# Transformer layer with grouped-query causal attention and 64 routed experts

A Trainium2 kernel in raw Bass, and a series of changes to it. Each change is traced through the code, then its result is given.

The kernel runs one transformer layer as consecutive stages: projection with rotary products, causal attention, output projection with routing, expert feed-forward, and combination of the chosen expert rows. Each stage programs the engines as separate instruction streams, and only counting semaphores order them: an instruction increments one with `then_inc`, and another engine waits with `wait_ge`. Operands are split into a HI and a LO half so that three sets of matmuls accumulate one product in PSUM. In `stage_project` each of the 20 heads passes through four blocks of 512 columns: matmul, `swap` on the scalar engine, `q_products` on the vector engine, `sum_products` on the Pool engine, then `q_hi_part`, `q_lo_part` and a store by SP. In `stage_attend` SP loads key, value and query chunks for each of four key heads and stores 32 output pairs per head.

## The inputs

The reference program's inputs, by name, type and shape:

~~~text
L0_attn_x: float32 [1, 2048, 512]
L0_attn_Wq: float32 [512, 2048]
L0_attn_bq: float32 [2048]
L0_attn_Wk: float32 [512, 512]
L0_attn_bk: float32 [512]
L0_attn_Wv: float32 [512, 512]
L0_attn_bv: float32 [512]
L0_attn_Wo: float32 [2048, 512]
L0_attn_bo: float32 [512]
L0_ffn_router_weight: float32 [64, 512]
L0_ffn_gate_up_proj: float32 [64, 512, 384]
L0_ffn_down_proj: float32 [64, 192, 512]
~~~

## The kernel

This version passes the check below. Parts that the changes do not touch are left out, as marked.

~~~python
from contextlib import ExitStack
import numpy as np
import concourse.bass as bass
from concourse import mybir
F32 = mybir.dt.float32
F32R = mybir.dt.float32r
BF16 = mybir.dt.bfloat16
I32 = mybir.dt.int32
U32 = mybir.dt.uint32
ALU = mybir.AluOpType
ACT = mybir.ActivationFunctionType
AX_X = mybir.AxisListType.X
P = 128
T = 2048
C = 512
H, HKV, HD = 16, 4, 128
G = H // HKV
E, TOPK, CAP = 64, 8, 256
I = 192
IT = I - P
NB = T // P
NC = C // P
NT = T // 512
EPS = 1e-5
MASKED = -1.0e30
HI, LO = 0, 1
SLOTS = E * CAP
CH = CAP // P
WO_EARLY = 12
# ... lines 30 to 38 left out
def stage_project(nc, passed, x, wqk, wv, bv, cos, sin, ident_d, qk_d, v_d):
    NH = H + HKV
    with ExitStack() as ctx:
        def sb(name, shape, dt=F32):
            return ctx.enter_context(nc.sbuf_tensor("p1_" + name, shape, dt))
        def ps(name, shape):
            return ctx.enter_context(nc.psum_tensor("p1_" + name, shape, F32))
        def sem(name):
            return ctx.enter_context(nc.semaphore("p1_" + name))
# ... lines 48 to 83 left out
        def _(sp):
# ... lines 85 to 89 left out
            def load_x(tb, k):
                sp.wait_ge(xt_done, tb - 1)
                sp.dma_start(xraw[k][:], x[bass.ds(tb * P, P), :]).then_inc(x_in[k], 16)
            def store_v(tb, k):
                sp.wait_ge(v_lo, tb + 1)
# ... lines 95 to 106 left out
            for tb in range(NB - 4, NB):
                store_v(tb, tb % 2)
            def head_step(i, first, last=False):
                for k in range(2):
                    n = i * 2 + k
                    if not last:
                        sp.wait_ge(w_lo, n + 1)
                        sp.dma_start(w_raw[k][:], wqk[bass.ds(n + 2, 1)].rearrange("o p m -> (o p) m")
                                     ).then_inc(w_in[k], 16)
                    for t in range(NT):
                        sp.wait_ge(q_lo, n * NT + (t + 1))
                        sp.dma_start(qk_d[bass.ds(n, 1), :, t].rearrange("o p h t -> (o p) h t"),
                                     qout[k][:, t].bitcast(F32)).then_inc(q_out[k], 16)
# ... lines 120 to 122 left out
            for k in range(2):
                sp.wait_ge(v_out[k], 16 * (NB // 2))
                sp.wait_ge(q_out[k], 16 * NT * (NH // 2))
        @block.tensor
        def _(pe):
            def transposes(tb, k, i, early):
                pe.wait_ge(x_in[k], i * 16 + 16)
                if not early:
                    pe.wait_ge(xt_lo, tb - 1)
                for c in range(NC):
                    last = nc.tensor.transpose(pt[k][:, c, :], xraw[k][:, c * P:(c + 1) * P], ident[:])
                last.then_inc(xt_done, 1)
            def project_v(tb, k, early):
                pe.wait_ge(xt_lo, tb + 1)
                if not early:
                    pe.wait_ge(v_full, tb - 1)
                for n, (a, b) in enumerate(split3(xt[k], wv_s)):
                    for c in range(NC):
                        last = nc.tensor.matmul(pv[k][:], a[:, c, :], b[:, c * C:(c + 1) * C],
                                                start=(n == 0 and c == 0), stop=(n == 2 and c == NC - 1))
                last.then_inc(v_mm, 1)
            pe.wait_ge(ident_in, 16)
            transposes(0, 0, 0, True)
            pe.wait_ge(wv_lo, 1)
            transposes(1, 1, 0, True)
            project_v(0, 0, True)
            transposes(2, 0, 1, False)
            project_v(1, 1, True)
            with pe.Fori(1, NB // 2 - 1) as i:
                transposes(i * 2 + 1, 1, i, False)
                project_v(i * 2, 0, False)
                transposes(i * 2 + 2, 0, i + 1, False)
                project_v(i * 2 + 1, 1, False)
            transposes(NB - 1, 1, NB // 2 - 1, False)
            project_v(NB - 2, 0, False)
            project_v(NB - 1, 1, False)
            pe.wait_ge(hi_kept, NB)
            pe.wait_ge(lo_kept, NB)
            def head_step(i, first):
                for k in range(2):
                    n = i * 2 + k
                    pe.wait_ge(w_lo, n + 1)
                    for t in range(NT):
                        if not (first and k == 0):
                            pe.wait_ge(q_swap, n * NT + t - NT + 1)
                        for m, (a, b) in enumerate(split3(w_s[k], xT)):
                            for c in range(NC):
                                last = nc.tensor.matmul(pq[t][:], a[:, c * P:(c + 1) * P],
                                                        b[:, c, t * 512:(t + 1) * 512],
                                                        start=(m == 0 and c == 0), stop=(m == 2 and c == NC - 1))
                        last.then_inc(q_mm, 1)
            loop(pe, NH // 2, head_step)
        @block.scalar
        def _(act):
            act.wait_ge(wv_in, 32)
            nc.scalar.copy(wv_s[HI][:], wv_raw[:]).then_inc(wv_hi, 1)
            def x_hi(tb, k, early):
                act.wait_ge(xt_done, tb + 1)
                if not early:
                    act.wait_ge(v_mm, tb - 1)
                    act.wait_ge(hi_kept, tb - 1)
                    act.wait_ge(lo_kept, tb - 1)
                nc.scalar.copy(xt[k][HI][:], pt[k][:]).then_inc(xt_hi, 1)
            def v_hi_part(tb, k, i, early):
# ... lines 187 to 194 left out
                x_hi(2 + k, k, False)
                v_hi_part(k, k, 0, True)
            with act.Fori(1, NB // 2 - 1) as i:
                for k in range(2):
                    x_hi(i * 2 + (2 + k), k, False)
                    v_hi_part(i * 2 + k, k, i, False)
            for k in range(2):
                v_hi_part(NB - 2 + k, k, NB // 2 - 1, False)
            def weights_hi(n, k, i, early):
                act.wait_ge(w_in[k], i * 16 + 16)
                if not early:
                    act.wait_ge(q_mm, n * NT - NT)
                nc.scalar.copy(bias[k][:], w_raw[k][:, NC * P:])
                nc.scalar.copy(w_s[k][HI][:], w_raw[k][:, 0:NC * P]).then_inc(w_hi, 1)
            def swap(q, n, k, t, early):
                act.wait_ge(q_mm, q + 1)
                if not early:
                    act.wait_ge(q_prod, q - 1)
                half = HD // 2
                if t == 0:
                    act.wait_ge(w_hi, n + 1)
                nc.scalar.activation(qb[t % 2][:], pq[t][:], ACT.Identity, bias=bias[k][:])
                nc.scalar.activation(sw[t % 2][0:half, :], pq[t][half:P, :], ACT.Identity, bias=bias[k][half:P])
                nc.scalar.activation(sw[t % 2][half:P, :], pq[t][0:half, :], ACT.Identity, bias=bias[k][0:half]
                                     ).then_inc(q_swap, 1)
            def q_hi_part(q, k, t, i, early):
                act.wait_ge(q_rot, q + 1)
                if t == 0 and not early:
                    act.wait_ge(q_out[k], i * (16 * NT))
                nc.scalar.copy(qout[k][:, t, HI, :], qr[t][:]).then_inc(q_hi, 1)
            weights_hi(0, 0, 0, True)
            def head_step(i, first, last=False):
                for k in range(2):
                    n = i * 2 + k
                    for t in range(NT):
                        q = i * (2 * NT) + (k * NT + t)
                        swap(q, n, k, t, first and k == 0 and t < 2)
                        if t > 0:
                            q_hi_part(q - 1, k, t - 1, i, first)
                        elif k > 0:
                            q_hi_part(q - 1, 0, NT - 1, i, first)
                        elif not first:
                            q_hi_part(q - 1, 1, NT - 1, i, False)
                        if t == 0 and not (last and k == 1):
                            weights_hi(n + 1, 1 - k, i + k, first and k == 0)
            head_step(0, True)
            with act.Fori(1, NH // 2 - 1) as i:
                head_step(i, False)
            head_step(NH // 2 - 1, False, last=True)
            q_hi_part(NH * NT - 1, 1, NT - 1, NH // 2 - 1, False)
        @block.vector
        def _(dve):
            dve.wait_ge(wv_hi, 1)
            nc.vector.tensor_tensor(wv_s[LO][:], wv_raw[:], wv_s[HI][:].bitcast(F32), ALU.subtract
                                    ).then_inc(wv_lo, 1)
            def x_lo(tb, k):
                dve.wait_ge(xt_hi, tb + 1)
                nc.vector.tensor_tensor(xt[k][LO][:], pt[k][:], xt[k][HI][:].bitcast(F32), ALU.subtract
                                        ).then_inc(xt_lo, 1)
            def keep_lo(tb, k):
                dve.wait_ge(xt_lo, tb + 1)
                nc.vector.tensor_copy(xT[LO][:, :, bass.ds(tb * P, P)], xt[k][LO][:].bitcast(F32)).then_inc(lo_kept, 1)
            def v_bias(tb, k, early):
                dve.wait_ge(v_mm, tb + 1)
# ... lines 259 to 278 left out
            for k in range(2):
                v_bias(NB - 2 + k, k, False)
                v_lo_part(NB - 2 + k, k)
            def weights_lo(n, k):
                dve.wait_ge(w_hi, n + 1)
                nc.vector.tensor_tensor(w_s[k][LO][:], w_raw[k][:, 0:NC * P], w_s[k][HI][:].bitcast(F32), ALU.subtract
                                        ).then_inc(w_lo, 1)
            def q_products(q, t, early):
                dve.wait_ge(q_swap, q + 1)
                if not early:
                    dve.wait_ge(q_rot, q - 1)
                k, cols = t % 2, slice(t * 512, (t + 1) * 512)
                nc.vector.tensor_tensor(rc[k][:], qb[k][:], cosT[:, cols], ALU.mult)
                nc.vector.tensor_tensor(rs[k][:], sw[k][:], sinT[:, cols], ALU.mult).then_inc(q_prod, 1)
            def q_lo_part(q, k, t):
                dve.wait_ge(q_hi, q + 1)
                nc.vector.tensor_tensor(qout[k][:, t, LO, :], qr[t][:], qout[k][:, t, HI, :].bitcast(F32),
                                        ALU.subtract).then_inc(q_lo, 1)
            dve.wait_ge(const_in, 32)
            weights_lo(0, 0)
            def head_step(i, first, last=False):
                for k in range(2):
                    n = i * 2 + k
                    if not (last and k == 1):
                        weights_lo(n + 1, 1 - k)
                    for t in range(NT):
                        q_products(n * NT + t, t, first and k == 0 and t < 2)
                        if t > 0:
                            q_lo_part(n * NT + t - 1, k, t - 1)
                        elif k > 0:
                            q_lo_part(n * NT - 1, 0, NT - 1)
                        elif not first:
                            q_lo_part(n * NT - 1, 1, NT - 1)
            head_step(0, True)
            with dve.Fori(1, NH // 2 - 1) as i:
                head_step(i, False)
            head_step(NH // 2 - 1, False, last=True)
            q_lo_part(NH * NT - 1, 1, NT - 1)
        @block.gpsimd
        def _(pool):
            def keep_hi(i, first):
                for k in range(2):
                    wait_alone(pool, passed, xt_hi, i * 2 + (k + 1))
                    nc.gpsimd.tensor_copy(xT[HI][:, :, bass.ds((i * 2 + k) * P, P)], xt[k][HI][:].bitcast(F32)
                                          ).then_inc(hi_kept, 1)
            loop(pool, NB // 2, keep_hi)
            def sum_products(i, first):
                for k in range(2):
                    for t in range(NT):
                        q = i * (2 * NT) + (k * NT + t)
                        pool.wait_ge(q_prod, q + 1)
                        if not (first and k == 0):
                            pool.wait_ge(q_lo, q - (NT - 1))
                        nc.gpsimd.tensor_tensor(qr[t][:], rc[t % 2][:], rs[t % 2][:], ALU.add).then_inc(q_rot, 1)
            loop(pool, NH // 2, sum_products)
def stage_attend(nc, passed, ident_d, mask_d, qk_d, v_d, o_d, wo, wo_raw, wo_in):
    U = NB * G
# ... lines 336 to 339 left out
    SG = [0]
    TG = [0]
# ... lines 342 to 344 left out
    PAIRS = U // 2
    KEEP = 5
    LAG = 3
    WEIGH = LAG + 2
    OUT = WEIGH + 2
# ... lines 350 to 357 left out
    with ExitStack() as ctx:
        def sb(name, shape, dt=F32):
            return ctx.enter_context(nc.sbuf_tensor("p2_" + name, shape, dt))
        def ps(name, shape):
            return ctx.enter_context(nc.psum_tensor("p2_" + name, shape, F32))
        def sem(name):
            return ctx.enter_context(nc.semaphore("p2_" + name))
# ... lines 365 to 382 left out
        S = ps("S", [P, 2, 1024])
        TP = [ps(f"TP{k}", [P, 4, P]) for k in range(2)]
        O = [ps(f"O{k}", [P, 2, P]) for k in range(2)]
# ... lines 386 to 393 left out
        weighed, o_hi, o_lo = sem("weighed"), sem("o_hi"), sem("o_lo")
        o_out = [sem(f"o_out{k}") for k in range(2)]
        FREE = 2
        block = ctx.enter_context(nc.Block())
        def load_q(sp, j, tc):
            sp.dma_start(q[tc % 2][:].bitcast(F32), qk_d[bass.ds(j * G, G), :, tc]
                         .rearrange("g p h t -> p g h t")).then_inc(q_in[tc % 2], 16)
        def load_next(sp, j):
            sp.dma_start(k_next[:].bitcast(F32), qk_d[bass.ds(j + H, 1), :, 0].rearrange("o p h t -> (o p) h t")
                         ).then_inc(next_in, 16)
            sp.dma_start(v_next[:].bitcast(F32), v_d[0:4, bass.ds(j, 1)].rearrange("b o p h d -> (o p) b h d")
                         ).then_inc(next_in, 16)
        def load_k(sp, j):
            for c in range(1, NT):
                sp.dma_start(kT[:, c].bitcast(F32), qk_d[bass.ds(j + H, 1), :, c].rearrange("o p h t -> (o p) h t")
                             ).then_inc(k_in[c], 16)
        def load_v(sp, j):
            for c in range(1, NT):
                sp.dma_start(v[:, c * 4:(c + 1) * 4, :, :].bitcast(F32), v_d[c * 4:(c + 1) * 4, bass.ds(j, 1)]
                             .rearrange("b o p h d -> (o p) b h d")).then_inc(v_in[c], 16)
        def lagged(i, lag, first):
            u = i - lag
            return (u, 0) if u >= 0 else None if first else (u + U, 1)
        def steps(eng, step, tail):
            def body(j, first):
                for i in range(U):
                    step(j, i, first)
            loop(eng, HKV, body)
            for i in range(U, U + tail + 1):
                step(HKV - 1, i, False)
        @block.sync
        def _(sp):
            sp.dma_start(ident[:], ident_d).then_inc(const_in, 16)
            sp.dma_start(maskf[:], mask_d).then_inc(const_in, 16)
            load_next(sp, 0)
            load_q(sp, 0, 0)
            def store(j, p):
                b, g = blk(2 * p), 2 * p % G
                sp.wait_ge(o_lo, j * PAIRS + (p + 1 + FREE))
                sp.dma_start(o_d[b, :, bass.ds(j, 1), g:g + 2].rearrange("p o g h t -> p (o g) h t"),
                             oT[p % 2][:].bitcast(F32)).then_inc(o_out[p % 2], 16)
            def head(j, first=False, last=False):
                if not first:
                    sp.wait_ge(scored, j * SG[U])
                load_k(sp, j)
                load_q(sp, j, 1)
                if not first:
                    store(j - 1, PAIRS - 2)
                    sp.wait_ge(weighed, j * PAIRS + FREE)
                load_v(sp, j)
                if not first:
                    store(j - 1, PAIRS - 1)
                for p in range(PAIRS - 2):
                    store(j, p)
                    if p == 5 and not last:
                        sp.wait_ge(k_first, j + 1)
                        sp.wait_ge(v_first, j + 1)
                        load_next(sp, j + 1)
                    if p in (6, 14, 22):
                        tc = p // 8
                        sp.wait_ge(scored, j * SG[U] + SG[16 * tc + 16])
                        if tc < 2:
                            load_q(sp, j, tc + 2)
                        elif not last:
                            load_q(sp, j + 1, 0)
            head(0, first=True)
            with sp.Fori(1, HKV - 1) as j:
                head(j)
            sp.dma_start(wo_raw[:], wo[:, 0:WO_EARLY, :]).then_inc(wo_in, 16)
            head(HKV - 1, last=True)
            for p in (PAIRS - 2, PAIRS - 1):
                store(HKV - 1, p)
            for k in range(2):
                sp.wait_ge(o_out[k], HKV * (8 * PAIRS))
        @block.tensor
        def _(pe):
            def scores(j, u, a, first):
# ... lines 471 to 473 left out
                elif u % 16 == 0 and a == 0:
                    pe.wait_ge(k_in[tc], j * 16 + 16)
                if u % 16 == 0 and a == 0:
                    pe.wait_ge(q_in[tc % 2], j * 32 + (16 + 16 * (tc // 2)))
# ... lines 478 to 486 left out
                    if c0 + w == width(u):
                        mm = nc.tensor.matmul(S[:, s, width(u) - P - a * 1024:width(u) - a * 1024], identb[:],
                                              maskb[:], start=False, stop=True, skip_group_check=True)
                mm.then_inc(scored, 1)
            def turn(j, back, u, t):
                if t % 2 == 0:
                    pe.wait_ge(normed, j * SG[U] + (SG[u] + t // 2 + 1 - back * SG[U]))
                n = TG[u] + t
                pe.wait_ge(turn_lo, j * TG[U] + (n + 1 - back * TG[U]))
                for s in range(4 * t, min(4 * t + 4, blk(u) + 1)):
                    mm = nc.tensor.transpose(TP[n % 2][:, s % 4, :], prob[u % KEEP][:, s * P:(s + 1) * P], ident[:])
                mm.then_inc(turned, 1)
            def weigh(j, back, p, part):
                nb = blk(2 * p) + 1
                cut = (nb + 1) // 2
                if part == 0:
                    if p == 0:
                        pe.wait_ge(v_first, j + 1)
                    elif p % 8 == 0:
                        pe.wait_ge(v_in[p // 8], j * 16 + 16)
                    pe.wait_ge(turn_lo, j * TG[U] + (TG[2 * p + 2] + FREE - back * TG[U]))
                    pe.wait_ge(o_lo, j * PAIRS + (p + 1 - back * PAIRS))
                for s in (range(cut), range(cut, nb))[part]:
                    for n, (x, y) in enumerate(split3([v[:, s, h, :] for h in (HI, LO)],
                                                      [pT[p % 2][h][:, s, :, :] for h in (HI, LO)])):
                        mm = nc.tensor.matmul(O[p % 2][:], x, y, start=(s == 0 and n == 0),
                                              stop=(s == nb - 1 and n == 2))
                        if s == nb - 1 and n == 2:
                            mm.then_inc(weighed, 1)
                        elif p == PAIRS - 1 and s == cut - 1 and n == 2:
                            mm.then_inc(v_free, 1)
# ... lines 518 to 533 left out
        def _(act):
# ... lines 535 to 538 left out
            def exp(j, u, a):
# ... lines 540 to 545 left out
                nc.scalar.activation(prob[k][:, a * 1024:a * 1024 + w], S[:, score_group(u, a), 0:w], ACT.Exp,
                                     bias=top[:, k:k + 1], accum_out=rsum[:, k, a:a + 1]).then_inc(exped, 1)
            def p_hi(j, back, u, t):
                n, p = TG[u] + t, u // 2
                act.wait_ge(turned, j * TG[U] + (n + 1 - back * TG[U]))
                if u % 2 == 0 and t == 0:
                    act.wait_ge(weighed, j * PAIRS + (p + 1 - back * PAIRS))
                m = min(4, blk(u) + 1 - 4 * t)
                nc.scalar.copy(pT[p % 2][HI][:, 4 * t:4 * t + m, u % 2, :], TP[n % 2][:, 0:m, :]).then_inc(turn_hi, 1)
            def out_hi(j, back, p, first):
                act.wait_ge(weighed, j * PAIRS + (p + 1 + FREE - back * PAIRS))
                if not (first and p < 2):
                    act.wait_ge(o_out[p % 2], j * (8 * PAIRS) + (16 * (p // 2) - back * 8 * PAIRS))
                nc.scalar.copy(oT[p % 2][:, :, HI, :], O[p % 2][:]).then_inc(o_hi, 1)
            def step(j, i, first):
# ... lines 561 to 572 left out
        def _(dve):
            dve.sem_inc(turn_lo, FREE)
            dve.sem_inc(o_lo, FREE)
            def take_k(j):
                dve.wait_ge(next_in, j * 32 + 32)
                nc.vector.tensor_copy(kT[:, 0], k_next[:].bitcast(F32)).then_inc(k_first, 1)
            def take_v(j, first):
                if not first:
                    dve.wait_ge(v_free, j)
                nc.vector.tensor_copy(v[:, 0:4], v_next[:].bitcast(F32)).then_inc(v_first, 1)
            def row_max(j, u, a):
# ... lines 584 to 587 left out
                r = nc.vector.reduce_max(out[:, k:k + 1], S[:, score_group(u, a), 0:w], AX_X, negate=True)
                r.then_inc(max_part if a == 1 else max_ready, 1)
                if a == 1:
                    dve.wait_ge(max_part, j * (SG[U] - U) + (SG[u + 1] - u - 1))
                    nc.vector.tensor_tensor(nm[:, k:k + 1], nmax[:, k:k + 1], nmax1[:, k:k + 1], ALU.min
                                            ).then_inc(max_ready, 1)
            def recip(j, back, u):
                k = u % KEEP
                dve.wait_ge(exped, j * SG[U] + (SG[u + 1] - back * SG[U]))
                if ngrp(u) == 1:
                    nc.vector.reciprocal(inv[:, k:k + 1], rsum[:, k, 0:1]).then_inc(inv_ready, 1)
                else:
                    nc.vector.scalar_tensor_tensor(den[:, k:k + 1], rsum[:, k, 0:1], part[:, k:k + 1], rsum[:, k, 1:2],
                                                   ALU.mult, ALU.add).then_inc(den_ready, 1)
                    dve.wait_ge(den_ready, j * (SG[U] - U) + (SG[u + 1] - u - 1 - back * (SG[U] - U)))
                    nc.vector.reciprocal(inv[:, k:k + 1], den[:, k:k + 1]).then_inc(inv_ready, 1)
            def p_lo(j, back, u, t):
                n, p = TG[u] + t, u // 2
                dve.wait_ge(turn_hi, j * TG[U] + (n + 1 - back * TG[U]))
                m = min(4, blk(u) + 1 - 4 * t)
                nc.vector.tensor_tensor(pT[p % 2][LO][:, 4 * t:4 * t + m, u % 2, :], TP[n % 2][:, 0:m, :],
                                        pT[p % 2][HI][:, 4 * t:4 * t + m, u % 2, :].bitcast(F32), ALU.subtract
                                        ).then_inc(turn_lo, 1)
            def out_lo(j, back, p):
                dve.wait_ge(o_hi, j * PAIRS + (p + 1 - back * PAIRS))
                nc.vector.tensor_tensor(oT[p % 2][:, :, LO, :], O[p % 2][:], oT[p % 2][:, :, HI, :].bitcast(F32),
                                        ALU.subtract).then_inc(o_lo, 1)
# ... lines 615 to 634 left out
        def _(pool):
            def step(j, first):
                for u in range(U):
                    k = u % KEEP
                    wait_alone(pool, passed, inv_ready, j * U + (u + 1))
                    for a in range(ngrp(u)):
                        cols = slice(a * 1024, min(width(u), a * 1024 + 1024))
                        scale = part[:, k:k + 1] if a < ngrp(u) - 1 else 1.0
                        nc.gpsimd.tensor_scalar(prob[k][:, cols], prob[k][:, cols], inv[:, k:k + 1], scale,
                                                ALU.mult, ALU.mult).then_inc(normed, 1)
            loop(pool, HKV, step)
def stage_route(nc, passed, x, wo, bo, rw, ident_d, lower_d, o_d, x1_d, slot_d, comb, wcomb, wo_raw, wo_in):
    with ExitStack() as ctx:
        def sb(name, shape, dt=F32):
            return ctx.enter_context(nc.sbuf_tensor("p3_" + name, shape, dt))
        def ps(name, shape):
            return ctx.enter_context(nc.psum_tensor("p3_" + name, shape, F32))
        def sem(name):
            return ctx.enter_context(nc.semaphore("p3_" + name))
        PARTS = 4
# ... lines 655 to 703 left out
        def load_block(sp, b, k):
            sp.dma_start(ot[k][:].bitcast(F32), o_d[bass.ds(b, 1)].rearrange("o p j g h t -> (o p) (j g) h t")).then_inc(ot_in[k], 16)
            sp.dma_start(xr[k][:], x[bass.ds(b * P, P), :]).then_inc(xr_in[k], 16)
        @block.sync
        def _(sp):
            for k in range(2):
                load_block(sp, k, k)
            sp.dma_start(ident[:], ident_d).then_inc(const_in, 16)
            sp.dma_start(wo_last[:], wo[:, WO_EARLY:, :]).then_inc(wo_last_in, 16)
            sp.dma_start(lower[:], lower_d).then_inc(const_in, 16)
            sp.dma_start(bo_b[:], bo.partition_broadcast(P)).then_inc(const_in, 16)
            sp.dma_start(rwT[:], rw).then_inc(const_in, 16)
            sp.wait_ge(zeroed, 1)
            sp.dma_start(slot_d.rearrange("(p s) o -> p (s o)", p=P), zero[:]).then_inc(zeroed, 16)
            def step(i, last=False):
                for k in range(2):
                    b = i * 2 + k
                    if not last:
                        sp.wait_ge(projected, b + 1)
                        sp.wait_ge(biased, b + 1)
                        load_block(sp, b + 2, k)
                    sp.wait_ge(normed, b + 1)
                    sp.dma_start(x1_d[bass.ds(b * P, P), :], x1[k][:]).then_inc(x1_out[k], 16)
            with sp.Fori(0, NB // 2 - 1) as i:
                step(i)
            step(NB // 2 - 1, last=True)
            for k in range(2):
                sp.wait_ge(x1_out[k], 16 * (NB // 2))
        @block.tensor
        def _(pe):
            PART = H // PARTS
# ... lines 735 to 784 left out
        def _(act):
            act.wait_ge(wo_in, 16)
            for n in range(PARTS):
                part = slice(n * H // PARTS, (n + 1) * H // PARTS)
                if n == PARTS - 1:
                    act.wait_ge(wo_last_in, 16)
                nc.scalar.copy(wo_s[HI][:, part, :], wo_part(n)).then_inc(wo_hi, 1)
            def step(i, first):
                for k in range(2):
                    b = i * 2 + k
                    act.wait_ge(var_ready, b + 1)
                    nc.scalar.activation(sd[:], mv[:, 1:2], ACT.Sqrt, bias=eps[:]).then_inc(sd_ready, 1)
                    act.wait_ge(turned, b + 1)
                    if not (first and k == 0):
                        act.wait_ge(routed, b)
                    nc.scalar.copy(x1T[:], xtp[:]).then_inc(copied, 1)
                    act.wait_ge(topped, b + 1)
                    nc.scalar.activation(et[:], top[:], ACT.Exp, bias=ntop[:], accum_out=esum[:]).then_inc(exped, 1)
            loop(act, NB // 2, step)
        @block.vector
        def _(dve):
# ... lines 806 to 836 left out
            def choose(b):
# ... lines 838 to 840 left out
                link(nc.vector.max_index(topi[:], top[:], lg[:]))
                nc.vector.tensor_scalar(ntop[:], top[:, 0:1], -1.0, None, ALU.mult).then_inc(topped, 1)
                link(nc.vector.tensor_copy(topf[:], topi[:]))
                link(nc.vector.tensor_tensor(hot[:], iota_e[:].unsqueeze(1).to_broadcast([P, TOPK, E]),
# ... lines 845 to 881 left out
        def _(pool):
            nc.gpsimd.iota(iota_e[:], [[1, E]], base=0, channel_multiplier=0, allow_small_or_imprecise_dtypes=True)
            for k in range(2):
                nc.gpsimd.iota(tok[k][:], [[0, 1]], base=k * P, channel_multiplier=1).then_inc(iota_ready, 1)
            pool.wait_ge(const_in, 64)
            def residual(b, k, i, early):
                pool.wait_ge(xr_in[k], i * 16 + 16)
                if not early:
                    pool.wait_ge(normed, b - 1)
                nc.gpsimd.tensor_tensor(xb[k][:], xr[k][:], bo_b[:], ALU.add).then_inc(biased, 1)
            def scatter(b, k, i, early):
                if not early:
                    wait_alone(pool, passed, scattered[k], i * (16 * TOPK))
                    nc.gpsimd.tensor_scalar(tok[k][:], tok[k][:], float(2 * P), None, ALU.add).then_inc(tok_next, 1)
                    pool.wait_ge(tok_next, b - 1)
                wait_alone(pool, passed, placed, b + 1)
                for n in range(TOPK):
                    nc.gpsimd.indirect_dma_start(
                        out=slot_d, out_offset=bass.IndirectOffsetOnAxis(ap=slot_i[k][:, n:n + 1], axis=0),
                        in_=tok[k][:], in_offset=None, bounds_check=SLOTS - 1, oob_is_err=False
                    ).then_inc(scattered[k], 16)
            for k in range(2):
                residual(k, k, 0, True)
            pool.wait_ge(iota_ready, 2)
            pool.wait_ge(zeroed, 17)
            def step(i, first, last=False):
                for k in range(2):
                    b = i * 2 + k
                    if not last:
                        residual(b + 2, k, i + 1, False)
                    scatter(b, k, i, first)
            step(0, True)
            with pool.Fori(1, NB // 2 - 1) as i:
                step(i, False)
            step(NB // 2 - 1, False, last=True)
            for k in range(2):
                pool.wait_ge(scattered[k], NB // 2 * (16 * TOPK))
def stage_experts(nc, passed, gu, dn, ident_d, slot_d, x1_d, y_d):
    PAIRS = E // 2
    GU = 3 * P
    with ExitStack() as ctx:
        def sb(name, shape, dt=F32):
            return ctx.enter_context(nc.sbuf_tensor("p4_" + name, shape, dt))
        def ps(name, shape):
            return ctx.enter_context(nc.psum_tensor("p4_" + name, shape, F32))
        def sem(name):
            return ctx.enter_context(nc.semaphore("p4_" + name))
        WCOLS = NC * GU + C
# ... lines 930 to 961 left out
        GUC, DNC = slice(0, NC * GU), slice(NC * GU, WCOLS)
# ... lines 963 to 982 left out
        def _(sp):
# ... lines 984 to 992 left out
            def load_t(i):
                if not first(i):
                    sp.wait_ge(t_lo, i)
                sp.dma_start(t_raw[:], dn[bass.ds(i, 1)].rearrange("o p n -> (o p) n")).then_inc(t_in, 16)
            def step(i, k):
                e = i * 2 + k
                if exists(ahead(i, k, 5)[0]):
                    load_gu(*ahead(i, k, 5))
                for c, done in ((0, y_a), (1, y_b)):
                    sp.wait_ge(done, e + 1)
                    sp.dma_start(y_d[bass.ds(e * CAP + c * P, P), :], y[k][c][:]).then_inc(y_out[k][c], 16)
                if exists(i + 2):
                    load_dn(i + 2, k)
# ... lines 1006 to 1019 left out
            for k in range(2):
                for c in range(CH):
                    sp.wait_ge(y_out[k][c], 16 * PAIRS)
        @block.tensor
        def _(pe):
# ... lines 1025 to 1075 left out
        def _(act):
# ... lines 1077 to 1098 left out
            def silu(i, k):
# ... lines 1100 to 1104 left out
                nc.scalar.activation(sg[:], pgu[:, 0, :], ACT.Silu).then_inc(silued, 1)
                nc.scalar.activation(sgt[half, :], prest[other, :], ACT.Silu).then_inc(rest_silued, 1)
            def rows(i, k):
                act.wait_ge(downed, i * 2 + (k + 1))
# ... lines 1109 to 1128 left out
        def _(dve):
# ... lines 1130 to 1146 left out
            def gate(i, k):
# ... lines 1148 to 1153 left out
                dve.wait_ge(rest_silued, e + 1)
                nc.vector.tensor_tensor(h[half, 1, :], prest[half, :], sgt[half, :], ALU.mult).then_inc(h_rest, 1)
            def rows(i, k):
                dve.wait_ge(downed, i * 2 + (k + 1))
# ... lines 1158 to 1182 left out
        def _(pool):
            def gather(i, k):
                e = i * 2 + k
                if not first(i):
                    pool.wait_ge(turned, e * CH - CH)
                nc.gpsimd.tensor_copy(idx[k][:], tableT[:, bass.ds(e, 1), :].rearrange("p o c -> p (o c)")
                                      ).then_inc(idx_ready, 1)
                wait_alone(pool, passed, idx_ready, e + 1)
                for c in range(CH):
                    nc.gpsimd.indirect_dma_start(
                        out=xg[k][c][:], out_offset=None, in_=x1_d,
                        in_offset=bass.IndirectOffsetOnAxis(ap=idx[k][:, c:c + 1], axis=0)).then_inc(x_in[k][c], 16)
            def split_h(i, k):
                e = i * 2 + k
                if not (first(i) and k == 0):
                    pool.wait_ge(downed, e)
                pool.wait_ge(h_main, e + 1)
                wait_alone(pool, passed, h_rest, e + 1)
                nc.gpsimd.tensor_scalar(h_s[HI][:], h[:], 1.0, 1.0, ALU.mult, ALU.mult).then_inc(h_part, 1)
                wait_alone(pool, passed, h_part, e + 1)
                nc.gpsimd.tensor_tensor(h_s[LO][:], h[:], h_s[HI][:].bitcast(F32), ALU.subtract).then_inc(h_split, 1)
            def step(i, k):
                for f, n in ((split_h, 1), (gather, 4)):
                    if exists(ahead(i, k, n)[0]):
                        f(*ahead(i, k, n))
            pool.wait_ge(table_ready, 3)
            gather(0, 0)
            gather(0, 1)
            gather(1, 0)
            split_h(0, 0)
            gather(1, 1)
            steps(pool, step)
def stage_combine(nc, passed, x1_d, y_d, comb, wcomb, out):
    with ExitStack() as ctx:
        def sb(name, shape, dt=F32):
            return ctx.enter_context(nc.sbuf_tensor("p5_" + name, shape, dt))
        def sem(name):
            return ctx.enter_context(nc.semaphore("p5_" + name))
# ... lines 1221 to 1235 left out
        def _(sp):
            for k in range(2):
                sp.dma_start(x1[k][:], x1_d[k * P:(k + 1) * P, :]).then_inc(x1_in[k], 16)
            def step(i, last=False):
                for k in range(2):
                    b = i * 2 + k
                    if not last:
                        sp.wait_ge(summed, b + 1)
                        sp.dma_start(x1[k][:], x1_d[bass.ds((b + 2) * P, P), :]).then_inc(x1_in[k], 16)
                    sp.wait_ge(normed, b + 1)
                    sp.dma_start(out[bass.ds(b * P, P), :], res[k][:]).then_inc(res_out[k], 16)
            with sp.Fori(0, NB // 2 - 1) as i:
                step(i)
            step(NB // 2 - 1, last=True)
            for k in range(2):
                sp.wait_ge(res_out[k], 16 * (NB // 2))
        @block.gpsimd
        def _(pool):
            def step(i, first):
                for k in range(2):
                    b = i * 2 + k
                    if not first:
                        pool.wait_ge(summed, b - 1)
                    nc.gpsimd.tensor_copy(idx[k][:], comb[:, bass.ds(b, 1), :].rearrange("p o k -> p (o k)")
                                          ).then_inc(indexed, 1)
                    wait_alone(pool, passed, indexed, b + 1)
                    for n in range(TOPK):
                        nc.gpsimd.indirect_dma_start(
                            out=rows[k][n][:], out_offset=None, in_=y_d,
                            in_offset=bass.IndirectOffsetOnAxis(ap=idx[k][:, n:n + 1], axis=0)).then_inc(rows_in[k][n], 16)
            loop(pool, NB // 2, step)
        @block.vector
        def _(dve):
            nc.vector.memset(eps[:], EPS).then_inc(eps_ready, 1)
            STEPS = TOPK + 1
            def step(i, first):
                for k in range(2):
                    b = i * 2 + k
                    dve.wait_ge(x1_in[k], i * 16 + 16)
                    for n in range(TOPK):
                        dve.wait_ge(rows_in[k][n], i * 16 + 16)
                        src = x1[k] if n == 0 else acc[k][(n - 1) % 2]
                        ins = nc.vector.scalar_tensor_tensor(
                            acc[k][n % 2][:], rows[k][n][:], wcomb[:, bass.ds(b, 1), n:n + 1].rearrange("p o k -> p (o k)"),
                            src[:], ALU.mult, ALU.add)
                        ins.then_inc(chain if n < TOPK - 1 else summed, 1)
                        if n < TOPK - 1:
                            dve.wait_ge(chain, b * STEPS + n + 1)
                        else:
                            dve.wait_ge(summed, b + 1)
                    total = acc[k][(TOPK - 1) % 2]
                    nc.vector.bn_stats(st[:], total[:]).then_inc(chain, 1)
                    wait_alone(dve, passed, chain, b * STEPS + TOPK)
                    nc.vector.bn_aggr(mv[:], st[:]).then_inc(var_ready, 1)
                    dve.wait_ge(sd_ready, b + 1)
                    nc.vector.reciprocal(rstd[:], sd[:]).then_inc(chain, 1)
                    dve.wait_ge(chain, b * STEPS + TOPK + 1)
                    if not first:
                        dve.wait_ge(res_out[k], i * 16)
                    nc.vector.tensor_scalar(res[k][:], total[:], mv[:, 0:1], rstd[:], ALU.subtract, ALU.mult
                                            ).then_inc(normed, 1)
            loop(dve, NB // 2, step)
        @block.scalar
        def _(act):
            act.wait_ge(eps_ready, 1)
            def step(i, first):
                for k in range(2):
                    act.wait_ge(var_ready, i * 2 + k + 1)
                    nc.scalar.activation(sd[:], mv[:, 1:2], ACT.Sqrt, bias=eps[:]).then_inc(sd_ready, 1)
            loop(act, NB // 2, step)
def build(nc, x, wqk, wv, bv, cos, sin, ident, mask, lower, wo, bo, rw, gu, dn, out):
    qk_d = nc.dram_tensor("qk_scratch", [H + HKV, HD, NT, 2, 512], F32, kind="Internal").ap()
    v_d = nc.dram_tensor("v_scratch", [NB, HKV, P, 2, HD], F32, kind="Internal").ap()
    o_d = nc.dram_tensor("o_scratch", [NB, HD, HKV, G, 2, P], F32, kind="Internal").ap()
    x1_d = nc.dram_tensor("x1_scratch", [T, C], F32, kind="Internal").ap()
    slot_d = nc.dram_tensor("slot_scratch", [SLOTS, 1], I32, kind="Internal").ap()
    y_d = nc.dram_tensor("y_scratch", [SLOTS, C], F32, kind="Internal").ap()
    with ExitStack() as ctx:
        comb = ctx.enter_context(nc.sbuf_tensor("comb", [P, NB, TOPK], F32))
        wcomb = ctx.enter_context(nc.sbuf_tensor("wcomb", [P, NB, TOPK], F32))
        passed = ctx.enter_context(nc.semaphore("passed"))
        stage_project(nc, passed, x, wqk, wv, bv, cos, sin, ident, qk_d, v_d)
        with nc.sbuf_tensor("wo_raw", [P, WO_EARLY, C], F32) as wo_raw, nc.semaphore("wo_in") as wo_in:
# ... lines 1319 to 1351 left out
_ORDER = ["x", "wqk", "wv", "bv", "cos", "sin", "ident", "mask", "lower", "wo", "bo", "rw", "gu", "dn"]
_INS = ["L0_attn_x", "L0_attn_Wq", "L0_attn_bq", "L0_attn_Wk", "L0_attn_bk", "L0_attn_Wv", "L0_attn_bv", "L0_attn_Wo",
        "L0_attn_bo", "L0_ffn_router_weight", "L0_ffn_gate_up_proj", "L0_ffn_down_proj"]
def kernel(**inputs):
# ... lines 1356 to 1360 left out
    for name in _ORDER:
        a = np.ascontiguousarray(arrays[name])
        feed[f"in_{name}"] = a
        args.append(nc.dram_tensor(f"in_{name}", a.shape, mybir.dt.from_np(a.dtype), kind="ExternalInput").ap())
    out = nc.dram_tensor("out", [T, C], F32, kind="ExternalOutput").ap()
# ... lines 1366 to 1369 left out
~~~

## The check

Each version is built for the chip and then run in the instruction-level simulator with its race detector on. The run must end, and the outputs must be finite and agree with the reference within bounds. A version can fail by a data race (a PSUM bank conflict among them), a semaphore race, a deadlock, NaN or inf, wrong values, a read of memory that it has not written, or a refusal by the build. The simulator fills memory that was never written with NaN and refuses most reads of bytes that still belong to an earlier tile.

## Change 1, to the kernel above

~~~diff
--- before.py
+++ after.py
@@ -204,6 +204,7 @@
                 act.wait_ge(w_in[k], i * 16 + 16)
                 if not early:
                     act.wait_ge(q_mm, n * NT - NT)
+                    act.wait_ge(q_swap, n * NT - NT)
                 nc.scalar.copy(bias[k][:], w_raw[k][:, NC * P:])
                 nc.scalar.copy(w_s[k][HI][:], w_raw[k][:, 0:NC * P]).then_inc(w_hi, 1)
             def swap(q, n, k, t, early):
@@ -229,19 +230,20 @@
                     for t in range(NT):
                         q = i * (2 * NT) + (k * NT + t)
                         swap(q, n, k, t, first and k == 0 and t < 2)
-                        if t > 0:
-                            q_hi_part(q - 1, k, t - 1, i, first)
+                        if t >= 2:
+                            q_hi_part(q - 2, k, t - 2, i, first)
                         elif k > 0:
-                            q_hi_part(q - 1, 0, NT - 1, i, first)
+                            q_hi_part(q - 2, 0, t + NT - 2, i, first)
                         elif not first:
-                            q_hi_part(q - 1, 1, NT - 1, i, False)
+                            q_hi_part(q - 2, 1, t + NT - 2, i, False)
                         if t == 0 and not (last and k == 1):
                             weights_hi(n + 1, 1 - k, i + k, first and k == 0)
             head_step(0, True)
             with act.Fori(1, NH // 2 - 1) as i:
                 head_step(i, False)
             head_step(NH // 2 - 1, False, last=True)
-            q_hi_part(NH * NT - 1, 1, NT - 1, NH // 2 - 1, False)
+            for t in (NT - 2, NT - 1):
+                q_hi_part(NH * NT - NT + t, 1, t, NH // 2 - 1, False)
         @block.vector
         def _(dve):
             dve.wait_ge(wv_hi, 1)
@@ -299,16 +301,16 @@
             def head_step(i, first, last=False):
                 for k in range(2):
                     n = i * 2 + k
-                    if not (last and k == 1):
-                        weights_lo(n + 1, 1 - k)
                     for t in range(NT):
                         q_products(n * NT + t, t, first and k == 0 and t < 2)
-                        if t > 0:
-                            q_lo_part(n * NT + t - 1, k, t - 1)
+                        if t >= 2:
+                            q_lo_part(n * NT + (t - 2), k, t - 2)
                         elif k > 0:
-                            q_lo_part(n * NT - 1, 0, NT - 1)
+                            q_lo_part(n * NT + (t - 2), 0, t + NT - 2)
                         elif not first:
-                            q_lo_part(n * NT - 1, 1, NT - 1)
+                            q_lo_part(n * NT + (t - 2), 1, t + NT - 2)
+                        if t == 0 and not (last and k == 1):
+                            weights_lo(n + 1, 1 - k)
             head_step(0, True)
             with dve.Fori(1, NH // 2 - 1) as i:
                 head_step(i, False)
~~~

The change makes `q_hi_part` and `q_lo_part` run two blocks behind `swap` and `q_products`, moves `weights_lo` after the first `q_products`, adds a `q_swap` wait to `weights_hi`, and rewrites the scalar engine's tail. Two things are to be checked: whether `q_lo_part` runs once for every block, so that `q_lo` reaches every awaited count, and whether `bias[k]` is rewritten only after the swaps reading it have finished.

`NH * NT` is 20 × 4 = 80 blocks, and each `q_lo_part` adds one to `q_lo`. In the first head step, `t` = 0 and 1 of `k` = 0 issue none; every later `t` issues block q - 2. The head steps cover blocks 0 to 77. The closing line `q_lo_part(NH * NT - 1, 1, NT - 1)` adds block 79 alone, so block 78 has no call and `q_lo` ends at 79.

SP's store for head 19, `t` = 2, needs 79. Block 79's increment supplies it, so head 17's low half would be sent; that fault is never compared, because the next store waits for `n * NT + (t + 1)` = 80. No instruction is left to raise `q_lo`.

Swaps of head n - 2 read the `bias[k]` that `weights_hi(n, ...)` rewrites. The wait for `n * NT - NT` swaps covers heads 0 to n - 2, and the increment sits on each swap's third activation of a strict FIFO queue. That place holds, but SP never leaves its last store and the stage cannot end.

Verdict: it deadlocks.

Result: the version deadlocked.

~~~text
DeadlockException: Deadlock detected!
simulate(): machine quiescent with 5 timeline(s) still parked — deadlock:
  The program has branches, so an instruction said to be still to come may never run.
  Core 0: SP is stuck at I-230 (DMACopy, kernel.py:118): p1_q_lo (Sem128) is 79 and must be >= 80. Everything found on this core that adds to it has run; DVE I-1215 (TensorTensor, kernel.py:297) is the last in program order.
  Core 0: PL is stuck at I-1344 (EventSemaphore): barrier_Pool_Activation_PE_DVE_SP_gather (Sem96) is 3 and must be >= 4. SP I-1341 (Drain, just before kernel.py:428) would add 1, but comes 4 instructions after I-230, where SP is stuck; 16 more instructions would add to it.
[cut]
~~~

## Change 2, to the kernel above

~~~diff
--- before.py
+++ after.py
@@ -156,14 +156,15 @@
             transposes(NB - 1, 1, NB // 2 - 1, False)
             project_v(NB - 2, 0, False)
             project_v(NB - 1, 1, False)
-            pe.wait_ge(hi_kept, NB)
-            pe.wait_ge(lo_kept, NB)
             def head_step(i, first):
                 for k in range(2):
                     n = i * 2 + k
                     pe.wait_ge(w_lo, n + 1)
                     for t in range(NT):
-                        if not (first and k == 0):
+                        if first and k == 0:
+                            pe.wait_ge(hi_kept, (t + 1) * NB // NT)
+                            pe.wait_ge(lo_kept, (t + 1) * NB // NT)
+                        else:
                             pe.wait_ge(q_swap, n * NT + t - NT + 1)
                         for m, (a, b) in enumerate(split3(w_s[k], xT)):
                             for c in range(NC):
@@ -204,6 +205,7 @@
                 act.wait_ge(w_in[k], i * 16 + 16)
                 if not early:
                     act.wait_ge(q_mm, n * NT - NT)
+                    act.wait_ge(q_swap, n * NT - NT)
                 nc.scalar.copy(bias[k][:], w_raw[k][:, NC * P:])
                 nc.scalar.copy(w_s[k][HI][:], w_raw[k][:, 0:NC * P]).then_inc(w_hi, 1)
             def swap(q, n, k, t, early):
~~~

The change replaces the tensor engine's full waits on `hi_kept` and `lo_kept` with a growing wait before each `pq[t]` group of the first head, and adds a `q_swap` wait to `weights_hi`. Two things are to be checked: whether the counts awaited at each `t` cover all `xT` columns that group reads, and whether the `q_swap` count in `weights_hi` is reachable from swaps issued before it.

Group `t` of head 0 reads `b[:, c, t * 512:(t + 1) * 512]`, token blocks 4t to 4t + 3. `keep_hi` and `keep_lo` each add one per block of 128 columns, and `(t + 1) * NB // NT` is 4, 8, 12, 16. `keep_hi` walks the blocks in order, and `x_hi` already takes `lo_kept` at `tb - 1` to include block tb - 2. The Trainium skill ("PSUM — Partial Sum Buffer") calls the VectorE and GpSimdE queues strict FIFO, so 4(t + 1) covers every column read. The last group of head 0 awaits all 16, and later heads follow it in the stream. Every transpose is issued before head 0, so the counts can arrive.

In head n, `weights_hi(n + 1, ...)` follows the swap of block 4n and awaits 4(n + 1) - 4 = 4n swaps. Blocks 0 to 4n - 1 were issued earlier on the same engine. The preceding `q_hi_part(q - 1, ...)` has already awaited `q_rot` at 4n, which `q_prod` and through it `q_swap` must precede. The added wait is met when it is reached.

Verdict: it passes the check.

Result: the version passed the check.

## Change 3, to the kernel above

~~~diff
--- before.py
+++ after.py
@@ -403,14 +403,12 @@
                          ).then_inc(next_in, 16)
             sp.dma_start(v_next[:].bitcast(F32), v_d[0:4, bass.ds(j, 1)].rearrange("b o p h d -> (o p) b h d")
                          ).then_inc(next_in, 16)
-        def load_k(sp, j):
-            for c in range(1, NT):
-                sp.dma_start(kT[:, c].bitcast(F32), qk_d[bass.ds(j + H, 1), :, c].rearrange("o p h t -> (o p) h t")
-                             ).then_inc(k_in[c], 16)
-        def load_v(sp, j):
-            for c in range(1, NT):
-                sp.dma_start(v[:, c * 4:(c + 1) * 4, :, :].bitcast(F32), v_d[c * 4:(c + 1) * 4, bass.ds(j, 1)]
-                             .rearrange("b o p h d -> (o p) b h d")).then_inc(v_in[c], 16)
+        def load_k(sp, j, c):
+            sp.dma_start(kT[:, c].bitcast(F32), qk_d[bass.ds(j + H, 1), :, c].rearrange("o p h t -> (o p) h t")
+                         ).then_inc(k_in[c], 16)
+        def load_v(sp, j, c):
+            sp.dma_start(v[:, c * 4:(c + 1) * 4, :, :].bitcast(F32), v_d[c * 4:(c + 1) * 4, bass.ds(j, 1)]
+                         .rearrange("b o p h d -> (o p) b h d")).then_inc(v_in[c], 16)
         def lagged(i, lag, first):
             u = i - lag
             return (u, 0) if u >= 0 else None if first else (u + U, 1)
@@ -435,16 +433,19 @@
             def head(j, first=False, last=False):
                 if not first:
                     sp.wait_ge(scored, j * SG[U])
-                load_k(sp, j)
+                load_k(sp, j, 1)
                 load_q(sp, j, 1)
                 if not first:
                     store(j - 1, PAIRS - 2)
+                    store(j - 1, PAIRS - 1)
                     sp.wait_ge(weighed, j * PAIRS + FREE)
-                load_v(sp, j)
-                if not first:
-                    store(j - 1, PAIRS - 1)
+                load_v(sp, j, 1)
                 for p in range(PAIRS - 2):
                     store(j, p)
+                    if p in (1, 8):
+                        load_k(sp, j, 2 + p // 8)
+                    if p in (3, 9):
+                        load_v(sp, j, 2 + p // 8)
                     if p == 5 and not last:
                         sp.wait_ge(k_first, j + 1)
                         sp.wait_ge(v_first, j + 1)
~~~

The change splits `load_k` and `load_v` into single-chunk loads, issues chunks 2 and 3 between the stores of a head, and moves the last store of the previous head before `load_v`. Two things are to be checked: whether no `store` ahead of a chunk's load depends on work awaiting that chunk's `k_in[c]` or `v_in[c]`, and whether each `kT` and `v` chunk is overwritten only after its last read.

Scores at `u` = 32 wait for `k_in[2]` and for `q_in[0]`, whose load `load_q(j, 2)` stands behind `store(j, 6)`; at `u` = 48 they need `load_q(j, 3)`, behind `store(j, 14)`. The key chunks now follow stores 1 and 8, and the value chunks stores 3 and 9. Pair 16 first reads value chunk 2 and pair 24 chunk 3, and neither can be weighed before `u` = 32 or 48 is scored. Each new load thus precedes a query load which the same work already awaited. Stores 8 and 9 use chunk 1, loaded at the head's start. `store(j - 1, PAIRS - 1)` needs the previous head's pair 31, whose weighing the next line awaited before `load_v` already; its output copies, `OUT` = 7 units behind, come before `u` = 16 of the new head, the first to read chunk 1.

`kT` chunks are last read by the previous head's scores, and `sp.wait_ge(scored, j * SG[U])` opens the head ahead of all three key loads. `v` chunks are last read by its pairs, and `sp.wait_ge(weighed, j * PAIRS + FREE)` stands ahead of all three value loads. Each chunk is loaded once per head, so `k_in[c]` and `v_in[c]` reach `j * 16 + 16`.

Verdict: it passes the check.

Result: the version passed the check.
